# A change to a kernel

A Trainium2 kernel in raw Bass. Each change is traced through the code before it is run; then its result is given, and at the end why.

## The inputs

The reference program's inputs, by name, type and shape:

~~~text
x: float32 [16, 224, 224, 32]
L0_conv_gamma: float32 [32]
L0_conv_beta: float32 [32]
L0_conv_moving_mean: float32 [32]
L0_conv_moving_var: float32 [32]
L1_conv_R_real: float32 [32, 32, 32, 32]
L1_conv_R_imag: float32 [32, 32, 32, 32]
L1_conv_W: float32 [32, 32]
L1_conv_b: float32 [32]
L2_conv_W: float32 [7, 7, 1, 32]
L2_conv_b: float32 [32]
L3_conv_R_real: float32 [32, 32, 64, 64]
L3_conv_R_imag: float32 [32, 32, 64, 64]
~~~

## The kernel

This version passes the check below. Parts that the changes do not touch are left out, as marked.

~~~python
import numpy as np
import concourse.bass as bass
from concourse import mybir
from contextlib import ExitStack
F32 = mybir.dt.float32
ALU = mybir.AluOpType
ACT = mybir.ActivationFunctionType
AX = mybir.AxisListType
H = 224
W = 224
C = 32
G = 16
T = 2
P = 128
ROW0 = (0, H - P)
ONCE = (slice(0, H // 2), slice(P - H // 2, P))
HALF = W // 2
CG = 4
NCG = C // CG
YQ = 28
# ... lines 21 to 37 stand in the diff
    def done(self, instruction):
        instruction.then_inc(self.sem, 1)
        self.k += 1
    def settle(self):
        self.engine.wait_ge(self.sem, self.base + self.k)
# ... lines 43 to 48 left out
def after(engine, sem, count):
    if not isinstance(count, int) or count > 0:
        engine.wait_ge(sem, count)
class Sample:
    def __init__(self, i, off):
# ... lines 54 to 60 stand in the diff
        self.dev = sb(name + "_dev", [rows, segments, G, 2])
        self.var = sb(name + "_var", [P, G])
# ... lines 63 to 65 left out
        self.ab = sb(name + "_ab", [P, 2, G, 2])
    def hand_over(self, dve, steps, last, sem):
        steps.done(last)
        steps.settle()
        dve.tensor_copy(self.bn[:].rearrange("p s g v -> p (s g v)"),
                        self.rows[:].rearrange("p s g v -> p (s g v)")).then_inc(sem, 1)
    def pe_mean(self, pe, st, once, tile_of, sem):
# ... lines 73 to 76 left out
    def dve_deviations(self, dve, steps, st, sem):
# ... lines 78 to 80 left out
        for s in range(self.segments):
            last = dve.tensor_tensor(self.dev[:, s], self.bn[:, s, :, 1:6:3],
                                     self.gm[0:self.nrows].unsqueeze(2).to_broadcast([self.nrows, G, 2]), ALU.subtract)
        steps.done(last)
        steps.settle()
# ... lines 86 to 95 stand in the diff
                             start=(s == 0), stop=(s == self.segments - 1))
        last.then_inc(sem, 1)
    def dve_variance(self, dve, steps, st, sem):
# ... lines 99 to 101 left out
        dve.tensor_scalar(self.var[:], self.t1[:], GN_EPS, None, ALU.add).then_inc(sem, 1)
    def dve_scales(self, dve, steps):
        newton(dve, steps, self.var[:], self.rs[:], self.t1[:], self.t2[:])
        steps.done(dve.scalar_tensor_tensor(out=self.t2[:], in0=self.gm[:], scalar=-1.0, in1=self.rs[:],
                                            op0=ALU.mult, op1=ALU.mult))
# ... lines 107 to 110 left out
    def row(self, k):
# ... lines 112 to 115 left out
    steps.done(dve.scalar_tensor_tensor(out=t2, in0=t1, scalar=-0.5, in1=v, op0=ALU.mult, op1=ALU.mult))
# ... lines 117 to 123 left out
        last = pe.matmul(st[:, 64 + k:65 + k], rows4[0:1, k, :], one[0:1, 0:1], start=True, stop=True)
    last.then_inc(sem, 1)
class Scope(ExitStack):
# ... lines 127 to 129 left out
    def sb(self, name, shape, dtype=F32):
        return self.enter_context(self.nc.sbuf_tensor(self.prefix + name, shape, dtype))
    def ps(self, name, shape):
        return self.enter_context(self.nc.psum_tensor(self.prefix + name, shape, F32))
    def sem(self, name):
        return self.enter_context(self.nc.semaphore(self.prefix + name))
def pass_fractal(nc, B, d, keep):
    UN = NCG * T
    PAIRS = UN // 2
    SLABS = (1, 2, 1, 1, 2, 1, 1, 2, 1, 2, 1)
    GROUPS = (4, 2, 3, 4, 2, 3, 4, 2, 3, 2, 3)
    with Scope(nc, "a_") as z:
        X = z.sb("X", [P, 2, T, W, C])
        H0 = z.sb("H0", [P, 2, WP, CG])
        Hb = z.sb("H", [P, 2, 3, WP, CG])
# ... lines 145 to 151 left out
        once = z.sb("once", [P, T, P])
        ident = z.sb("ident", [P, P])
# ... lines 154 to 156 left out
        setup = z.sb("setup", [P, 8, C])
# ... lines 158 to 166 left out
        cf = z.sb("cf", [P, 2, 2, C])
# ... lines 168 to 173 left out
        PS = z.ps("PS", [P, 8, 512])
# ... lines 175 to 179 left out
        sem = {n: z.sem(n) for n in names}
        x_in = [[z.sem(f"x_in{k}{t}") for t in range(T)] for k in range(2)]
        x1_stored = [z.sem(f"x1_stored{t}") for t in range(T)]
        block = z.enter_context(nc.Block())
# ... lines 184 to 189 left out
        def looped(engine, body, steps=None, per_turn=0):
# ... lines 191 to 201 left out
        def _(sp):
            for dst, src in ((band, d["band"]), (Fr, d["F1"]), (Dc, d["D1bd"]), (once, d["once1"]),
                             (ident, d["ident"])):
                sp.dma_start(dst[:], src).then_inc(sem["const_in"], 16)
            for k, name in enumerate(("gamma", "beta", "mean", "var")):
                sp.dma_start(par4[:, k, :], d[name].rearrange("(a c) -> a c", a=1).to_broadcast([P, C]))\
                  .then_inc(sem["const_in"], 16)
            def load(s, t):
                sp.dma_start(X[:, s.par, t], d["x"][s.e, ROW0[t]:ROW0[t] + P]).then_inc(x_in[s.par][t], 16)
            def finish(s, following):
                for t in range(T):
                    done = NCG * (t + 1)
# ... lines 214 to 241 left out
            pool.memset(half[:], -0.5).then_inc(sem["setup"], 1)
# ... lines 243 to 247 left out
            pool.wait_ge(sem["setup"], 1)
# ... lines 249 to 262 left out
        def _(act):
            def scale(s, u):
# ... lines 265 to 270 left out
                for k in range(0, CG, 2):
                    c = cg * CG + k
                    last = act.activation(H0[:, u % 2, PAD:PAD + W, k:k + 2], X[:, s.par, t, :, c:c + 2], ACT.Relu,
                                          scale=cf[:, s.par, 0, c:c + 1], bias=cf[:, s.par, 1, c:c + 1])
                last.then_inc(sem["xs_ready"], 1)
            def logs(s, u, j):
# ... lines 277 to 282 left out
                b0 = 2 * (j % 2)
                act.activation(out, PS[:, b0:b0 + 2, 0:2 * W], ACT.Ln, bias=eps[:, 0:1]).then_inc(sem["ln_done"], 1)
            def affine(s, u, k):
# ... lines 286 to 291 left out
                last = act.activation(X1[:, u % 4, :, k], L[:, u % 2, 0, :, k], ACT.Identity,
                                      scale=alp[:, 0, c:c + 1], bias=alp[:, 1, c:c + 1])
# ... lines 294 to 315 left out
                               ACT.Copy).then_inc(sem["zev_done"], 1)
# ... lines 317 to 344 left out
            act.wait_ge(sem["setup"], 2)
# ... lines 346 to 366 left out
                after(pe, sem["zev_done"], U(s, u) - 1)
# ... lines 368 to 374 left out
                after(pe, sem["zev_done"], U(s, 2 * w + 2))
# ... lines 376 to 416 left out
            pe.wait_ge(sem["const_in"], 9 * 16)
            pe.wait_ge(sem["setup"], 1)
            looped(pe, body)
        @block.vector
        def _(dve):
            steps = Steps(dve, sem["dve_step"])
            dve.wait_ge(sem["const_in"], 9 * 16)
            dve.wait_ge(sem["setup"], 1)
# ... lines 425 to 435 left out
            dve.tensor_copy(mv[:, 0], mv[:, 1]).then_inc(sem["setup"], 1)
# ... lines 437 to 459 left out
            def add(s, u):
                t, cg = divmod(u, NCG)
                after(dve, sem["z_ready"], U(s, u) + 1)
                for j in range(2):
                    g = 2 * cg + j
                    mine = X1[:, u % 4, :, 2 * j:2 * j + 2]
                    last = dve.scalar_tensor_tensor(out=mine, in0=mine, scalar=1.0,
                                                    in1=X[:, s.par, t, :, 2 * g:2 * g + 2], op0=ALU.mult, op1=ALU.add,
                                                    accum_out=total[:, s.par, t, g:g + 1])
                last.then_inc(sem["x1_ready"], 1)
# ... lines 470 to 515 left out
            def coefficients(s):
                two = [P, 2, C]
# ... lines 518 to 593 left out
def mix_modes(nc, name, B, pairs, d, spec, out, R, acol, bcol, groups=1):
# ... lines 595 to 599 left out
    with Scope(nc, name) as z:
        Rb = z.sb("R", [P, 2, SC, 64])
# ... lines 602 to 605 left out
        PS = z.ps("PS", [P, 8, 512])
# ... lines 607 to 609 left out
        block = z.enter_context(nc.Block())
# ... lines 611 to 632 left out
        def _(dve):
# ... lines 634 to 638 left out
            def prepare(sc, par, i):
                dve.wait_ge(in_[par], i * (16 + 16 * parts) + (16 + 16 * parts))
                for h in range(2):
# ... lines 642 to 644 left out
                    rows = slice(64 * h, 64 * h + 64)
# ... lines 646 to 705 left out
def pass_spectral(nc, B, d, keep):
    NQ = W // 16
    PAIRS = NQ // 2
# ... lines 709 to 711 left out
    RING = 7
    CHUNKS = C // 4
    with Scope(nc, "c_") as z:
        XC = z.sb("XC", [P, RING, 2, 16 * C])
        XO = z.sb("XO", [P, 2, T, NP, C, NY])
        UT = z.sb("UT", [C, 16, 2, 64])
        V = z.sb("V", [P, 2, HALF, C])
# ... lines 719 to 722 left out
        bias = z.sb("bias", [1, C])
        cst = z.sb("cst", [1, B, C])
# ... lines 725 to 734 stand in the diff
                 "xt_ready", "xt_done", "f_ready", "f_done", "st_in", "st_out", "root_in", "root_out",
                 "dve_step", "stored", "pads")
        sem = {n: z.sem(n) for n in names}
        xin = [z.sem(f"xin{k}") for k in range(RING)]
        block = z.enter_context(nc.Block())
        def turns(engine, body, steps=None, per_turn=0):
# ... lines 741 to 749 left out
            body(None, 0, B - 1, None)
# ... lines 751 to 757 stand in the diff
                sp.dma_start(XC[:, n % RING],
                             d["x1"][e, ROW0[t]:ROW0[t] + P].rearrange("r (h q y) c -> r h q (y c)", h=2, q=PAIRS)[:, :, p])\
                  .then_inc(xin[n % RING], 16)
            def store(e, par, piece):
                t, ph = divmod(piece, NP)
                r0 = PADR + t * (H // 2)
                sp.dma_start(d["x2"][e, r0:r0 + H // 2, ph], XO[ONCE[t], par, t, ph]).then_inc(sem["stored"], 16)
# ... lines 765 to 782 left out
        @block.gpsimd
        def _(pool):
            for h in range(2):
# ... lines 786 to 793 stand in the diff
                                   .rearrange("r (k v) -> (r k) v", k=8), zero[0:8 * n, :]).then_inc(sem["pads"], 16)
# ... lines 795 to 799 left out
            def root(e):
                pool.wait_ge(sem["root_in"], e + 1)
                pool.tensor_tensor(st.rs[:], st.var[:], half[:], ALU.pow).then_inc(sem["root_out"], 1)
# ... lines 803 to 811 left out
        def _(pe):
# ... lines 813 to 815 left out
                after(pe, sem["vev_done"], e * CHUNKS + k)
# ... lines 817 to 829 left out
            def row_sums(e, par, n):
                p, t = divmod(n, T)
                after(pe, sem["f_done"], e * UNITS + (n - 1))
                bank = 2 + 2 * (n % 2)
                for h in range(2):
                    rows = slice(64 * h, 64 * h + 64)
# ... lines 836 to 850 left out
                pe.wait_ge(sem["vev_done"], e * CHUNKS + CHUNKS)
# ... lines 852 to 866 left out
            pe.wait_ge(sem["const_in"], 7 * 16)
# ... lines 868 to 882 left out
                   .then_inc(sem["vev_done"], 1)
# ... lines 884 to 902 left out
        @block.vector
# ... lines 904 to 909 stand in the diff
            steps.settle()
            steps.done(dve.tensor_scalar(cst[:], cst[:], float(W), None, ALU.mult))
            steps.settle()
            def modes(e):
                dve.wait_ge(sem["ys_in"], e * 32 + 32)
                dve.tensor_tensor(UT[0:1, 0, 0, 0:C], UT[0:1, 0, 0, 0:C], cst[:, bass.ds(e, 1), :].squeeze(1),
                                  ALU.add).then_inc(sem["ys_ready"], 1)
            def weights(e, par):
                after(dve, sem["f_ready"], e * UNITS - UNITS)
                dve.tensor_scalar(Ws[:, par], Wbd[:], keep.acol1[:, bass.ds(e, 1)], None, ALU.mult)\
# ... lines 920 to 926 stand in the diff
            def scales(prev):
                dve.wait_ge(sem["st_out"], prev * 2 + 2)
                st.dve_variance(dve, steps, ST, sem["root_in"])
# ... lines 930 to 933 left out
            def body(e, par, prev, nxt):
# ... lines 935 to 942 left out
                for n in range(UNITS):
# ... lines 944 to 946 left out
                    if n == 3 and nxt is not None:
# ... lines 948 to 960 stand in the diff
                        if n == 0:
# ... lines 962 to 974 left out
            weights(0, 0)
# ... lines 976 to 1016 stand in the diff
            body(1, 0, True)
# ... lines 1018 to 1024 left out
            body(None, B - 1, False)
        @block.sync
# ... lines 1027 to 1037 stand in the diff
                if e is None:
                    return
                for cg in range(NCG):
                    sp.wait_ge(sem["x3_ready"], e * C + (cg + 1) * CG)
                    if cg < 4:
                        load(e, cg + 4)
                    elif more:
                        load(e + 1, cg - 4)
# ... lines 1046 to 1062 stand in the diff
            pool.memset(one[:], 1.0)
            pool.memset(N2[:], 0.0).then_inc(sem["setup"], 1)
            pool.wait_ge(sem["setup"], 1)
            with pool.Fori(0, B) as e:
                pool.wait_ge(sem["root_in"], e + 1)
                pool.tensor_tensor(st.rs[:], st.var[:], half[:], ALU.pow).then_inc(sem["root_out"], 1)
        @block.tensor
# ... lines 1070 to 1088 stand in the diff
                if quarter == 0:
                    pe.wait_ge(sem["zev_done"], e * NCG + NCG)
# ... lines 1091 to 1097 left out
            def body(e, prev, more):
                for c in range(C):
                    if prev is None and c in BANDS:
                        pe.wait_ge(bands_in[BANDS.index(c)], 16)
# ... lines 1102 to 1118 left out
            pe.wait_ge(sem["const_in"], NCONST * 16)
            pe.wait_ge(sem["setup"], 1)
            turns(pe, body)
        @block.scalar
        def _(act):
            def reload(e, cg):
                after(act, sem["xp_ready"], e * NCG + (cg - 1))
                for t in range(T):
                    act.dma_start(XR[:, cg % 2, t], d["x3"][e, t * R:t * R + R, cg]).then_inc(x3in[cg % 2], 16)
            def by_channel(e, cg):
                act.wait_ge(x3in[cg % 2], e * 128 + (32 * (cg // 2) + 32))
# ... lines 1130 to 1136 stand in the diff
                    after(act, sem["modes_ready"], e * 4)
# ... lines 1138 to 1144 stand in the diff
                k = quarter % 2
                act.wait_ge(sem["modes_ready"], e * 4 + (quarter + 1))
                after(act, mst[k], e * 32 + 16 * (quarter // 2))
# ... lines 1148 to 1159 stand in the diff
                            by_channel(prev, (c - 4) // 3)
                        if 6 <= c <= 27 and c % 3 == 0:
                            keep_rows_done(prev, (c - 6) // 3)
                        if 5 <= c <= 20 and c % 3 == 2:
# ... lines 1164 to 1177 stand in the diff
        @block.vector
        def _(dve):
# ... lines 1180 to 1209 stand in the diff
                    cg, k = divmod(c, CG)
                    if prev is not None:
                        if 5 <= c <= 26 and c % 3 == 2:
                            statistics(prev, (c - 5) // 3)
                        if c == 28:
                            dve.wait_ge(sem["st_out"], prev * 3 + 1)
                            st.dve_deviations(dve, steps, ST, sem["st_in"])
                        if c == 30:
                            dve.wait_ge(sem["st_out"], prev * 3 + 2)
                            st.dve_variance(dve, steps, ST, sem["root_in"])
                        if c == 31:
                            dve.wait_ge(sem["root_out"], prev + 1)
                            st.dve_scales(dve, steps)
                            for j in range(2):
                                last = dve.tensor_copy(rows4[0:1, j].rearrange("p (q c) -> p q c", c=C),
                                                       st.row(j)[0:1].unsqueeze(1).to_broadcast([1, 4, C]))
                            last.then_inc(sem["st_in"], 1)
# ... lines 1227 to 1262 stand in the diff
        sem = {n: z.sem(n) for n in names}
# ... lines 1264 to 1266 left out
        block = z.enter_context(nc.Block())
# ... lines 1268 to 1287 left out
                sp.dma_start(dst[:], src).then_inc(sem["const_in"], 16)
# ... lines 1289 to 1297 left out
        def _(pe):
            def over_columns(e16, par, cp):
                after(pe, sem["vev_done"], e16 + cp)
# ... lines 1301 to 1307 stand in the diff
            def over_rows(e16, cp):
# ... lines 1309 to 1315 stand in the diff
            def pair(i):
# ... lines 1317 to 1325 left out
            pe.wait_ge(sem["const_in"], 32)
# ... lines 1327 to 1329 left out
        @block.scalar
        def _(act):
            def sample(e):
# ... lines 1333 to 1339 stand in the diff
        @block.vector
        def _(dve):
            def pair(i):
                for par in range(2):
                    e16 = i * 32 + 16 * par
                    after(dve, out_[par], i * (32 * STORES))
                    for cp in range(16):
# ... lines 1347 to 1349 left out
                        dve.wait_ge(sem["f_ready"], e16 + (cp + 1))
                        for t in range(T):
# ... lines 1352 to 1358 stand in the diff
            with dve.Fori(1, B // 2) as i:
                pair(i)
        @block.gpsimd
        def _(pool):
            with pool.Fori(0, B // 2) as i:
                for par in range(2):
                    pool.wait_ge(sem["f_done"], i * 32 + (16 * par + 16))
                    for t in range(T):
                        for y0 in range(0, W, W // STORES):
                            pool.dma_start(d["out"][i * 2 + par, t * R:t * R + R, y0:y0 + W // STORES, :],
                                           OUT[:, par, t, y0:y0 + W // STORES, :]).then_inc(out_[par], 16)
            for par in range(2):
                pool.wait_ge(out_[par], (B // 2) * 32 * STORES)
def tables():
    f = np.float64
    x = np.arange(H)
    rows = np.stack([ROW0[t] + np.arange(P) for t in range(T)])
    counts = np.zeros((T, P))
    for t in range(T):
        counts[t, ONCE[t]] = 1
# ... lines 1379 to 1382 left out
    for name, n in (("1", 32), ("3", 64)):
# ... lines 1384 to 1400 left out
        t["G" + name] = inv.reshape(2 * n, T, -1)
    bd = np.zeros((NYQ, YQ, CG, CG, 32))
    for c in range(CG):
# ... lines 1404 to 1421 stand in the diff
    n = Rr.shape[2]
    m = Rr.shape[3]
    re, im = (np.asarray(r).reshape(C, C, 2, n // 2, m).transpose(2, 1, 3, 4, 0) for r in (Rr, Ri))
# ... lines 1425 to 1430 left out
    pass
# ... lines 1432 to 1438 stand in the diff
        pass_fractal(nc, B, d, keep)
        mix_modes(nc, "b1_", B, 512, d, d["spec1"], d["y1"], d["R1"], keep.acol1, keep.bcol1)
# ... lines 1441 to 1445 left out
def kernel(x, L0_conv_gamma, L0_conv_beta, L0_conv_moving_mean, L0_conv_moving_var, L1_conv_R_real, L1_conv_R_imag,
# ... lines 1447 to 1449 left out
    B = x.shape[0]
    arrays = tables()
# ... lines 1452 to 1458 left out
    wbd = np.zeros((P, P), np.float32)
    for k in range(4):
# ... lines 1461 to 1477 stand in the diff
    for name, a in arrays.items():
# ... lines 1479 to 1486 left out
~~~

## The check

Each version is built for the chip and then run in the instruction-level simulator with its race detector on. The run must end, and the outputs must be finite and agree with the reference within bounds. A version can fail by a data race, a semaphore race, a deadlock, NaN or inf, wrong values, a read of memory that it has not written, or a refusal by the build. The simulator fills memory that was never written with NaN and refuses most reads of bytes that still belong to an earlier tile. The race detector takes semaphore waits and drains, with what follows from them, as order. Queue order serves between TensorE's matmuls and transposes, except in the row-tile case below; on another engine it does not order a compute instruction's write after an earlier compute instruction's read, whatever the distance. It also counts as data races, when nothing orders them, two engines on one PSUM bank and 32-partition quadrant, reads included; two matmuls from different row tiles of one tiling mode into one bank and quadrant; and two Pool instructions in which different Q7 cores both read or both write the same 16 partitions, the cores being counted from each operand's start partition. A wait on an engine's compute instruction covers its earlier compute instructions. Most reads of SBUF or PSUM bytes last written under another tensor's name are refused, padding included.

## Change 1, to the kernel above

~~~diff
--- before.py
+++ after.py
@@ -21,17 +21,21 @@
 NYQ = W // YQ
 GN_EPS = 1e-5
 ROWSTAT = 1.0 / (2 * H)
-NP = 4
-NY = W // NP
-NB = 9
-RB = 26
+NP = 6
+NY = -(-W // NP)
+FULL = W // NP
+TAIL = W % NP
+NB = 15
+RB = 15
 PADR = 3
+HR = RB + 2 * PADR
 ROWS2 = RB * NB + 6
 ROWS3 = RB * NB
 PAD = 8
 WP = 240
 SCALES = (16, 8, 2, 4)
 LEVEL = {2: 0, 4: 1, 8: 2}
+SIGMA2 = 2.25
 class Steps:
     def __init__(self, engine, sem):
         self.engine, self.sem, self.base, self.k = engine, sem, 0, 0
@@ -54,7 +58,8 @@
         self.e, self.par, self.use = i * 2 + off, off % 2, i + off // 2
 class GroupStats:
     def __init__(self, sb, name, segments, count, ahead=False, rows=P):
-        self.segments, self.count, self.nrows = segments, count, rows
+        counts = count if isinstance(count, tuple) else (count,)
+        self.segments, self.counts, self.nrows = segments, counts, rows
         self.bn = sb(name + "_bn", [rows, segments, G, 6])
         self.rows = sb(name + "_rows", [rows, segments, G, 6]) if ahead else self.bn
         self.gm = sb(name + "_gm", [P, G])
@@ -86,10 +91,13 @@
         flat = self.dev[:].rearrange("p s g k -> p (s g k)")
         steps.done(dve.tensor_tensor(flat, flat, flat, ALU.mult))
         steps.settle()
-        pairs = self.dev[:].rearrange("p s g k -> p (s g) k")
-        dve.scalar_tensor_tensor(out=pairs, in0=self.bn[:].rearrange("p s g v -> p (s g) v")[:, :, 2:6:3],
-                                 scalar=1.0 / self.count, in1=pairs, op0=ALU.mult,
-                                 op1=ALU.add).then_inc(sem, 1)
+        each = self.segments // len(self.counts)
+        for k, count in enumerate(self.counts):
+            of = slice(k * each, k * each + each)
+            pairs = self.dev[:, of].rearrange("p s g k -> p (s g) k")
+            last = dve.scalar_tensor_tensor(out=pairs, in0=self.bn[:, of].rearrange("p s g v -> p (s g) v")[:, :, 2:6:3],
+                                            scalar=1.0 / count, in1=pairs, op0=ALU.mult, op1=ALU.add)
+        last.then_inc(sem, 1)
     def pe_variance(self, pe, st, once, tile_of, sem):
         for s in range(self.segments):
             last = pe.matmul(st[:, C:2 * C], once[:, tile_of(s), :], self.dev[:, s],
@@ -725,10 +733,10 @@
         zero = z.sb("zero", [P, NP * C * NY // 8])
         Di = z.sb("Di", [C, W])
         Gr = z.sb("G", [P, T, P])
-        once = z.sb("once", [P, T, P])
+        once = z.sb("once", [P, 2 * T, P])
         ident = z.sb("ident", [P, P])
         half = z.sb("half", [P, G])
-        st = GroupStats(z.sb, "st", T, W)
+        st = GroupStats(z.sb, "st", 2 * T, (NP * FULL, TAIL))
         PS = z.ps("PS", [P, 8, 512])
         ST = PS[:, 6, :]
         names = ("const_in", "setup", "cst_in", "ys_in", "ys_ready", "w_ready", "vps_ready", "vev_done",
@@ -751,7 +759,7 @@
         @block.sync
         def _(sp):
             for dst, src in ((Wbd, d["wbd"]), (WT, d["wt"]), (bias, d["b1"]), (Di, d["Di1"]), (Gr, d["G1"]),
-                             (once, d["once1"]), (ident, d["ident"])):
+                             (once, d["once2"]), (ident, d["ident"])):
                 sp.dma_start(dst[:], src).then_inc(sem["const_in"], 16)
             def load(e, n):
                 p, t = divmod(n, T)
@@ -786,8 +794,10 @@
                 pool.dma_start(UT[:, :, h, :], d["y1"][0, h].rearrange("(a b) v -> b a v", b=C))\
                     .then_inc(sem["ys_in"], 16)
             pool.memset(half[:], -0.5).then_inc(sem["setup"], 1)
+            pool.memset(XO[:].rearrange("p k t h c y -> p (k t) (h c) y")[:, :, TAIL * C:, FULL:], 0.0)\
+                .then_inc(sem["setup"], 1)
             pool.memset(zero[:], 0.0).then_inc(sem["setup"], 1)
-            pool.wait_ge(sem["setup"], 2)
+            pool.wait_ge(sem["setup"], 3)
             for r0, n in ((0, PADR), (PADR + H, ROWS2 - PADR - H)):
                 for e in range(B):
                     pool.dma_start(d["x2"][e, r0:r0 + n].rearrange("r p c y -> r (p c y)")
@@ -904,6 +914,7 @@
         def _(dve):
             steps = Steps(dve, sem["dve_step"])
             dve.wait_ge(sem["const_in"], 7 * 16)
+            dve.wait_ge(sem["setup"], 2)
             dve.wait_ge(sem["cst_in"], 1)
             steps.done(dve.tensor_tensor(cst[:], PS[0:1, 5, 0:B * C].rearrange("p (e c) -> p e c", c=C),
                                          bias[:].unsqueeze(1).to_broadcast([1, B, C]), ALU.add))
@@ -920,7 +931,9 @@
                    .then_inc(sem["w_ready"], 1)
             def statistics(par, i):
                 t, g = divmod(i, G)
-                return dve.bn_stats(st.bn[:, t, g, :], XO[:, par, t, :, 2 * g:2 * g + 2, :].rearrange("p k c y -> p k (c y)"))
+                mine = XO[:, par, t, :, 2 * g:2 * g + 2, :]
+                dve.bn_stats(st.bn[:, t, g, :], mine[:, :, :, 0:FULL])
+                return dve.bn_stats(st.bn[:, T + t, g, :], mine[:, 0:TAIL, :, FULL])
             def deviations(prev):
                 dve.wait_ge(sem["st_out"], prev * 2 + 1)
                 st.dve_deviations(dve, steps, ST, sem["st_in"])
@@ -948,13 +961,13 @@
                         modes(nxt)
                     dve.wait_ge(sem["f_ready"], e * UNITS + (n + 1))
                     for h in range(2):
-                        q = p + PAIRS * h
-                        for ph in range(NP):
+                        y0 = HALF * h + 16 * p
+                        for y in range(y0 // NP, (y0 + 15) // NP + 1):
+                            first, end = max(y0, NP * y), min(y0 + 16, NP * y + NP)
+                            cols = slice((first - y0) * C, (end - y0) * C)
                             last = dve.scalar_tensor_tensor(
-                                out=XO[:, par, t, ph, :, 4 * q:4 * q + 4].rearrange("p c y -> p y c"),
-                                in0=PS[:, 2 + 2 * (n % 2) + h, :].rearrange("p (y k c) -> p k y c", c=C, k=NP)[:, ph],
-                                scalar=0.0,
-                                in1=XC[:, n % RING, h].rearrange("p (y k c) -> p k y c", c=C, k=NP)[:, ph],
+                                out=XO[:, par, t, first - NP * y:end - NP * y, :, y].rearrange("p k c -> p (k c)"),
+                                in0=PS[:, 2 + 2 * (n % 2) + h, cols], scalar=0.0, in1=XC[:, n % RING, h, cols],
                                 op0=ALU.max, op1=ALU.add)
                     last.then_inc(sem["f_done"], 1)
                     if prev is not None:
@@ -976,41 +989,45 @@
             turns(dve, body, steps, per_turn=keep.steps_c)
 def pass_conv(nc, B, d, keep):
     R = H // 2
-    NW = NB * NY
+    BANK = ((0, 8), (8, NB))
+    SPARE = P // 2 - 1
+    HALVES = (slice(0, P // 2), slice(P // 2, P))
+    def first_of(ph):
+        return (P // 2) * (ph // 3) + HR * (ph % 3)
     with Scope(nc, "d_") as z:
-        Bd = z.sb("Bd", [P, C * 3, P])
+        Bd = z.sb("Bd", [P, C * 2, P])
         X2 = z.sb("X2", [P, 4, NB, CG, NY])
-        N2 = z.sb("N2", [P, 4, NB, NY + 2])
-        Rl = z.sb("R", [P, 2, NW])
+        N2 = z.sb("N2", [P, 4, NB, NY + 1])
         X3 = z.sb("X3", [P, 2, NB, CG, NY])
         XR = z.sb("XR", [R, 2, T, NP, CG, NY])
-        XP = z.sb("XP", [R, 2, CG, T, NP, NY])
+        XP = z.sb("XP", [R, 2, CG, T, W])
         Zs = z.sb("Zs", [HALF, 2, P * C])
         SO = z.sb("SO", [P, 2, 512])
         Fr = z.sb("F", [R, T, P])
         Dc = z.sb("D", [HALF, 2, 64])
         rowstat = z.sb("rowstat", [R, 1, P])
-        inside = z.sb("inside", [P, 2])
-        b2 = z.sb("b2", [P, C])
+        inside = z.sb("inside", [P, 4 + NB])
+        ab = z.sb("ab", [P, 2, C])
         cf = z.sb("cf", [P, 3, 2, C])
+        rim = z.sb("rim", [P, C, NB])
         half = z.sb("half", [P, G])
         one = z.sb("one", [1, 1])
         rows4 = z.sb("rows4", [1, 2, P])
         st = GroupStats(z.sb, "st", T, W, rows=R)
         PS = z.ps("PS", [P, 8, 512])
         ST = PS[:, 7, :]
-        names = ("const_in", "setup", "n2_ready", "conv_ready", "relu_ready", "x3_ready", "xp_ready",
+        names = ("const_in", "setup", "cf_ready", "n2_ready", "rim_ready", "conv_ready", "x3_ready", "xp_ready",
                  "bn_read", "zps_ready", "zev_done", "modes_ready", "modes_out", "mst0", "mst1", "st_in", "st_out",
                  "root_in", "root_out", "dve_step")
         sem = {n: z.sem(n) for n in names}
         x2in = [z.sem(f"x2in{k}") for k in range(4)]
         x3in, x3out = ([z.sem(f"{s}{k}") for k in range(2)] for s in ("x3in", "x3out"))
         mst = (sem["mst0"], sem["mst1"])
-        NCONST = 5
+        NCONST = 6
         bands_in = [z.sem(f"bands_in{k}") for k in range(2)]
         BANDS = (0, 12, C)
         row, sample2 = NP * C * NY, ROWS2 * NP * C * NY
-        blocks = bass.AP(d["x2"].tensor, 0, [[sample2, B], [C * NY, NP], [row, 32], [RB * row, NB], [1, C * NY]])
+        blocks = bass.AP(d["x2"].tensor, 0, [[sample2, B], [C * NY, NP], [row, HR], [RB * row, NB], [1, C * NY]])
         block = z.enter_context(nc.Block())
         def turns(engine, body, steps=None, per_turn=0):
             body(0, None, True)
@@ -1027,11 +1044,11 @@
         def _(sp):
             def load(e, cg):
                 for ph in range(NP):
-                    sp.dma_start(X2[32 * ph:32 * ph + 32, cg % 4].rearrange("r b c y -> r b (c y)"),
+                    sp.dma_start(X2[first_of(ph):first_of(ph) + HR, cg % 4].rearrange("r b c y -> r b (c y)"),
                                  blocks[e, ph, :, :, cg * CG * NY:(cg + 1) * CG * NY]).then_inc(x2in[cg % 4], 16)
             def store(e, cg):
                 for ph in range(NP):
-                    rows = slice(32 * ph + PADR, 32 * ph + PADR + RB)
+                    rows = slice(first_of(ph) + PADR, first_of(ph) + PADR + RB)
                     sp.dma_start(d["x3"][e, :, cg, ph].rearrange("(b r) c y -> r b (c y)", r=RB),
                                  X3[rows, cg % 2].rearrange("r b c y -> r b (c y)")).then_inc(x3out[cg % 2], 16)
             def body(e, prev, more):
@@ -1046,17 +1063,18 @@
                     store(e, cg)
             for dst, src in ((Fr, d["F3"]), (Dc, d["D3"]), (rowstat, d["rowstat"]), (inside, d["inside"])):
                 sp.dma_start(dst[:], src).then_inc(sem["const_in"], 16)
-            sp.dma_start(b2[:], d["b2"].rearrange("(a c) -> a c", a=1).to_broadcast([P, C])).then_inc(sem["const_in"], 16)
+            for p in (SPARE, P - 1):
+                sp.dma_start(X2[p:p + 1].rearrange("p k b c y -> p (k b c y)"), d["nil"]).then_inc(sem["const_in"], 16)
             load(0, 0)
             bands = Bd[:].rearrange("p n m -> p (n m)")
             for k in range(2):
-                cols = slice(BANDS[k] * 3 * P, BANDS[k + 1] * 3 * P)
+                cols = slice(BANDS[k] * 3 * P, BANDS[k + 1] * 2 * P)
                 sp.dma_start(bands[:, cols], d["bands"][:, cols]).then_inc(bands_in[k], 16)
             for cg in range(1, 4):
                 load(0, cg)
             turns(sp, body)
             for k in range(2):
-                sp.wait_ge(x3out[k], B * 256)
+                sp.wait_ge(x3out[k], B * (64 * NP))
         @block.gpsimd
         def _(pool):
             pool.memset(half[:], -0.5)
@@ -1070,19 +1088,21 @@
         def _(pe):
             def conv(e, c):
                 pe.wait_ge(sem["n2_ready"], e * C + (c + 1))
-                after(pe, sem["relu_ready"], e * C + (c - 1))
-                for s in range(3):
-                    last = pe.matmul(PS[:, c % 2, 0:NW], Bd[:, c * 3 + s, :], N2[:, c % 4, :, s:s + NY],
-                                     start=(s == 0), stop=(s == 2))
+                pe.wait_ge(sem["rim_ready"], e * C + (c + 1))
+                after(pe, sem["x3_ready"], e * C + (c - 1))
+                for s in range(2):
+                    for k, (b0, b1) in enumerate(BANK):
+                        last = pe.matmul(PS[:, 2 * (c % 2) + k, 0:(b1 - b0) * NY], Bd[:, c * 2 + s, :],
+                                         N2[:, c % 4, b0:b1, s:s + NY], start=(s == 0), stop=(s == 1))
                 last.then_inc(sem["conv_ready"], 1)
             def over_rows(e, cg):
                 pe.wait_ge(sem["xp_ready"], e * NCG + (cg + 1))
-                after(pe, sem["zev_done"], e * NCG + (cg - 1))
+                after(pe, sem["zev_done"], e * NCG + cg)
                 for yc in range(2):
                     for k in range(CG):
                         for t in range(T):
-                            last = pe.matmul(PS[0:HALF, 2 + 2 * (cg % 2) + yc, k * P:k * P + P],
-                                             XP[:, cg % 2, k, t, 2 * yc:2 * yc + 2, :].rearrange("p k y -> p (k y)"),
+                            last = pe.matmul(PS[0:HALF, 4 + yc, k * P:k * P + P],
+                                             XP[:, cg % 2, k, t, HALF * yc:HALF * yc + HALF],
                                              Fr[:, t, :], start=(t == 0), stop=(t == T - 1))
                 last.then_inc(sem["zps_ready"], 1)
             def over_columns(e, quarter):
@@ -1130,7 +1150,10 @@
                 after(act, sem["zps_ready"], e * NCG + (cg - 1))
                 after(act, sem["bn_read"], e * NCG + (cg - 1))
                 for t in range(T):
-                    last = act.activation(XP[:, cg % 2, :, t], XR[:, cg % 2, t].rearrange("p k c y -> p c k y"), ACT.Copy)
+                    whole, end = XP[:, cg % 2, :, t, 0:NP * FULL], XP[:, cg % 2, :, t, NP * FULL:W]
+                    act.activation(whole.rearrange("p c (k y) -> p c k y", k=NP),
+                                   XR[:, cg % 2, t, :, :, 0:FULL].rearrange("p k c y -> p c k y"), ACT.Copy)
+                    last = act.activation(end, XR[:, cg % 2, t, 0:TAIL, :, FULL].rearrange("p k c -> p c k"), ACT.Copy)
                 last.then_inc(sem["xp_ready"], 1)
             def keep_rows_done(e, cg):
                 if cg == 0:
@@ -1138,7 +1161,7 @@
                 act.wait_ge(sem["zps_ready"], e * NCG + (cg + 1))
                 for yc in range(2):
                     last = act.activation(Zs[:, yc].rearrange("p (q c) -> p c q", c=C)[:, CG * cg:CG * cg + CG, :],
-                                          PS[0:HALF, 2 + 2 * (cg % 2) + yc, :].rearrange("p (c q) -> p c q", c=CG),
+                                          PS[0:HALF, 4 + yc, :].rearrange("p (c q) -> p c q", c=CG),
                                           ACT.Copy)
                 last.then_inc(sem["zev_done"], 1)
             def keep_modes(e, quarter):
@@ -1148,12 +1171,28 @@
                 act.activation(SO[:, k, :], PS[:, 6, :], ACT.Copy).then_inc(sem["modes_out"], 1)
                 act.wait_ge(sem["modes_out"], e * 4 + (quarter + 1))
                 act.dma_start(d["spec3"][e, :, quarter * 512:quarter * 512 + 512], SO[:, k, :]).then_inc(mst[k], 16)
+            def norm(e, c):
+                cg, k = divmod(c, CG)
+                if c == 0:
+                    after(act, sem["cf_ready"], e + 1)
+                if k == 0:
+                    act.wait_ge(x2in[cg % 4], e * (32 * NP) + 16 * NP * (cg // 4 + 1))
+                after(act, sem["conv_ready"], e * C + (c - 3))
+                for v, b0, b1 in ((1, 0, 1), (2, NB - 1, NB), (0, 1, NB - 1)):
+                    last = act.activation(N2[:, c % 4, b0:b1, 1:1 + FULL], X2[:, cg % 4, b0:b1, k, 0:FULL], ACT.Identity,
+                                          scale=cf[:, v, 0, c:c + 1], bias=cf[:, v, 1, c:c + 1])
+                last.then_inc(sem["n2_ready"], 1)
             def body(e, prev, more):
                 for c in range(C):
+                    if e is not None:
+                        if c + 2 < C:
+                            norm(e, c + 2)
+                        elif more:
+                            norm(e + 1, c + 2 - C)
                     if prev is not None:
                         if c == 1:
                             for k in range(2):
-                                act.wait_ge(x3out[k], prev * 256 + 256)
+                                act.wait_ge(x3out[k], prev * (64 * NP) + 64 * NP)
                             reload(prev, 0)
                             reload(prev, 1)
                         if 4 <= c <= 25 and c % 3 == 1:
@@ -1164,14 +1203,12 @@
                             reload(prev, (c - 5) // 3 + 2)
                         if c >= 29:
                             keep_modes(prev, c - 29)
-                    if e is not None:
-                        act.wait_ge(sem["conv_ready"], e * C + (c + 1))
-                        after(act, sem["x3_ready"], e * C + (c - 1))
-                        act.activation(Rl[:, c % 2], PS[:, c % 2, 0:NW], ACT.Relu, scale=2.25,
-                                       bias=b2[:, c:c + 1]).then_inc(sem["relu_ready"], 1)
                 if prev is not None:
                     keep_modes(prev, 3)
-            act.wait_ge(sem["setup"], 2)
+            act.wait_ge(sem["setup"], 1)
+            act.wait_ge(sem["const_in"], NCONST * 16)
+            norm(0, 0)
+            norm(0, 1)
             turns(act, body)
             for k in range(2):
                 act.wait_ge(mst[k], B * 32)
@@ -1180,30 +1217,48 @@
             steps = Steps(dve, sem["dve_step"])
             dve.wait_ge(sem["const_in"], NCONST * 16)
             dve.wait_ge(sem["setup"], 1)
-            dve.tensor_scalar(b2[:], b2[:], 2.25, None, ALU.mult).then_inc(sem["setup"], 1)
+            steps.done(dve.memset(X3[HALVES[1]].rearrange("p k b c y -> p (k b c) y")[:, :, FULL:], 0.0))
+            steps.settle()
             def factors(e):
-                steps.done(dve.tensor_copy(cf[:, 0].rearrange("p k c -> p (k c)"),
+                steps.done(dve.tensor_copy(ab[:].rearrange("p k c -> p (k c)"),
                                            keep.ab2[:, bass.ds(e, 1), :].squeeze(1)))
                 steps.settle()
-                for k in range(2):
-                    last = dve.tensor_scalar(cf[:, 1 + k], cf[:, 0], inside[:, k:k + 1], None, ALU.mult)
-                steps.done(last)
+                steps.done(dve.tensor_tensor(rim[:], ab[:, 1].unsqueeze(2).to_broadcast([P, C, NB]),
+                                             inside[:, 4:4 + NB].unsqueeze(1).to_broadcast([P, C, NB]), ALU.mult))
+                for v in range(3):
+                    dve.tensor_scalar(cf[:, v, 0], ab[:, 0], inside[:, v:v + 1], None, ALU.mult)
+                    last = dve.tensor_scalar(cf[:, v, 1], ab[:, 1], inside[:, v:v + 1], inside[:, 3:4], ALU.mult, ALU.add)
+                last.then_inc(sem["cf_ready"], 1)
                 steps.settle()
-            def norm(e, c):
+                steps.done(dve.tensor_scalar(rim[:], rim[:], inside[:, 3:4], None, ALU.add))
+                steps.settle()
+                after(dve, sem["cf_ready"], e + 1)
+            def norm_rim(e, c):
                 cg, k = divmod(c, CG)
                 if k == 0:
-                    dve.wait_ge(x2in[cg % 4], e * 128 + (64 * (cg // 4) + 64))
+                    dve.wait_ge(x2in[cg % 4], e * (32 * NP) + 16 * NP * (cg // 4 + 1))
                 after(dve, sem["conv_ready"], e * C + (c - 3))
-                for v, b0, b1 in ((1, 0, 1), (2, NB - 1, NB), (0, 1, NB - 1)):
-                    last = dve.tensor_scalar(N2[:, c % 4, b0:b1, 1:1 + NY], X2[:, cg % 4, b0:b1, k, :],
-                                             cf[:, v, 0, c:c + 1], cf[:, v, 1, c:c + 1], ALU.mult, ALU.add)
-                last.then_inc(sem["n2_ready"], 1)
+                dve.scalar_tensor_tensor(out=N2[:, c % 4, :, 1 + FULL], in0=X2[:, cg % 4, :, k, FULL],
+                                         scalar=cf[:, 0, 0, c:c + 1], in1=rim[:, c, :], op0=ALU.mult,
+                                         op1=ALU.add).then_inc(sem["rim_ready"], 1)
+            def add(e, c):
+                cg, k = divmod(c, CG)
+                if k == 0:
+                    after(dve, x3out[cg % 2], e * (64 * NP) + (16 * NP) * (cg // 2))
+                dve.wait_ge(sem["conv_ready"], e * C + (c + 1))
+                for h, rows in enumerate(HALVES):
+                    for bank, (b0, b1) in enumerate(BANK):
+                        conv = PS[rows, 2 * (c % 2) + bank, 0:(b1 - b0) * NY].rearrange("p (b y) -> p b y", y=NY)
+                        last = dve.scalar_tensor_tensor(out=X3[rows, cg % 2, b0:b1, k, 0:NY - h], in0=conv[:, :, h:],
+                                                        scalar=0.0, in1=X2[rows, cg % 4, b0:b1, k, 0:NY - h],
+                                                        op0=ALU.max, op1=ALU.add)
+                last.then_inc(sem["x3_ready"], 1)
             def statistics(e, cg):
                 dve.wait_ge(sem["xp_ready"], e * NCG + (cg + 1))
                 for j in range(CG // 2):
                     for t in range(T):
                         last = dve.bn_stats(st.rows[:, t, cg * CG // 2 + j, :],
-                                            XP[:, cg % 2, 2 * j:2 * j + 2, t].rearrange("p c k y -> p c (k y)"))
+                                            XP[:, cg % 2, 2 * j:2 * j + 2, t])
                 last.then_inc(sem["bn_read"], 1)
             def body(e, prev, more):
                 for c in range(C):
@@ -1227,36 +1282,33 @@
                     if e is None:
                         continue
                     if c + 2 < C:
-                        norm(e, c + 2)
+                        norm_rim(e, c + 2)
                     elif more:
                         if c + 2 == C:
                             dve.wait_ge(sem["n2_ready"], e * C + C)
                             factors(e + 1)
-                        norm(e + 1, c + 2 - C)
-                    if k == 0:
-                        after(dve, x3out[cg % 2], e * 256 + 64 * (cg // 2))
-                    dve.wait_ge(sem["relu_ready"], e * C + (c + 1))
-                    dve.tensor_tensor(X3[:, cg % 2, :, k, :], Rl[:, c % 2].rearrange("p (b y) -> p b y", y=NY),
-                                      X2[:, cg % 4, :, k, :], ALU.add).then_inc(sem["x3_ready"], 1)
+                        norm_rim(e + 1, c + 2 - C)
+                    add(e, c)
                 if prev is not None:
                     dve.wait_ge(sem["st_out"], prev * 3 + 3)
                     steps.done(dve.tensor_copy(keep.acol3[:, bass.ds(prev, 1)], ST[:, 64:65]))
                     steps.done(dve.tensor_copy(keep.bcol3[:, bass.ds(prev, 1)], ST[:, 65:66]))
             factors(0)
-            norm(0, 0)
-            norm(0, 1)
+            norm_rim(0, 0)
+            norm_rim(0, 1)
             turns(dve, body, steps, per_turn=keep.steps_d)
 def pass_inverse(nc, B, d, keep):
     R = H // 2
     LG = 8
     NLG = C // LG
     STORES = 4
+    WY = NP * NY
     with Scope(nc, "e_") as z:
         X3 = z.sb("X3", [R, NLG, T, LG // CG, NP, CG, NY])
-        OUT = z.sb("OUT", [R, 2, T, W, C])
+        OUT = z.sb("OUT", [R, 2, T, WY, C])
         UT = z.sb("UT", [P, 2, 32, 2, 32])
-        V = z.sb("V", [P, 4, 2, W])
-        Di = z.sb("Di", [P, W])
+        V = z.sb("V", [P, 4, 2, WY])
+        Di = z.sb("Di", [P, WY])
         Gr = z.sb("G", [P, T, R])
         PS = z.ps("PS", [P, 8, 512])
         names = ("const_in", "vps_ready", "vev_done", "f_ready", "f_done", "out0", "out1")
@@ -1301,7 +1353,7 @@
                 for two in range(2):
                     for k in range(2):
                         half = slice(64 * k, 64 * k + 64)
-                        last = pe.matmul(PS[:, 2 * two + k, 0:W],
+                        last = pe.matmul(PS[:, 2 * two + k, 0:WY],
                                          UT[half, par].rearrange("b a h (q c) -> b (a h q) c", c=C // 2)[:, :, cp + two],
                                          Di[half, :], start=True, stop=True)
                 last.then_inc(sem["vps_ready"], 2)
@@ -1309,7 +1361,7 @@
                 pe.wait_ge(sem["vev_done"], e16 + (cp + 1))
                 after(pe, sem["f_done"], e16 + (cp - 1))
                 for t in range(T):
-                    last = pe.matmul(PS[0:R, 4 + 2 * (cp % 2) + t, 0:2 * W], Gr[:, t, :],
+                    last = pe.matmul(PS[0:R, 4 + 2 * (cp % 2) + t, 0:2 * WY], Gr[:, t, :],
                                      V[:, cp % 4].rearrange("p k y -> p (k y)"),
                                      start=True, stop=True)
                 last.then_inc(sem["f_ready"], 1)
@@ -1333,7 +1385,7 @@
                 for cp in range(16):
                     act.wait_ge(sem["vps_ready"], e * 16 + (cp + 1))
                     after(act, sem["f_ready"], e * 16 + (cp - 3))
-                    act.activation(V[:, cp % 4], PS[:, 2 * (cp % 2):2 * (cp % 2) + 2, 0:W], ACT.Copy).then_inc(sem["vev_done"], 1)
+                    act.activation(V[:, cp % 4], PS[:, 2 * (cp % 2):2 * (cp % 2) + 2, 0:WY], ACT.Copy).then_inc(sem["vev_done"], 1)
             sample(0)
             with act.Fori(1, B) as e:
                 sample(e)
@@ -1352,7 +1404,7 @@
                             for c in range(2):
                                 last = dve.tensor_tensor(
                                     OUT[:, par, t, :, 2 * cp + c].rearrange("p (y k) -> p k y", k=NP),
-                                    PS[0:R, 4 + 2 * (cp % 2) + t, c * W:c * W + W].rearrange("p (k y) -> p k y", k=NP),
+                                    PS[0:R, 4 + 2 * (cp % 2) + t, c * WY:c * WY + WY].rearrange("p (k y) -> p k y", k=NP),
                                     X3[:, lg, t, k // 2, :, 2 * (k % 2) + c, :], ALU.add)
                         last.then_inc(sem["f_done"], 1)
             pair(0)
@@ -1404,18 +1456,29 @@
         bd[:, :, c, c, :] = t["Di1"].T.reshape(NYQ, YQ, 32)
     t["D1bd"] = bd.reshape(NYQ, YQ * CG, CG * 32).transpose(1, 0, 2)
     del t["D1"]
-    by_phase = np.arange(W).reshape(NY, NP).T.reshape(-1)
+    by_phase = np.concatenate([np.arange(NP * FULL).reshape(FULL, NP).T.reshape(-1), np.arange(NP * FULL, W)])
     t["D3"] = t["Di3"].T[by_phase].reshape(2, HALF, 64).transpose(1, 0, 2)
-    t["Di3"] = t["Di3"][:, by_phase]
+    padded = np.concatenate([t["Di3"], np.zeros((64, NP * NY - W))], 1)
+    t["Di3"] = padded.reshape(64, NY, NP).transpose(0, 2, 1).reshape(64, NP * NY)
     t["Di3"] = np.concatenate([t["Di3"]] * 2, 0)
     t["G1"] = np.concatenate([t["G1"]] * 2, 0)
     t["F3"] = t["F3all"]
     del t["F3all"]
-    block = np.arange(NB)[None, :] * RB - PADR + np.tile(np.arange(32), NP)[:, None]
-    t["inside"] = ((block >= 0) & (block < H))[:, [0, NB - 1]]
+    row = np.full(P, -H)
+    phase = np.full(P, NP)
+    for ph in range(NP):
+        first = (P // 2) * (ph // 3) + HR * (ph % 3)
+        row[first:first + HR], phase[first:first + HR] = np.arange(HR), ph
+    block = np.arange(NB)[None, :] * RB - PADR + row[:, None]
+    rows_in = (block >= 0) & (block < H)
+    spare = np.arange(P) == P // 2 - 1
+    t["inside"] = SIGMA2 * np.concatenate([(phase < NP)[:, None], rows_in[:, [0, NB - 1]], spare[:, None],
+                                           rows_in & (phase < TAIL)[:, None]], 1)
+    t["nil"] = np.zeros((1, 4 * NB * CG * NY))
     t["rowstat"] = np.full((H // 2, 1, P), ROWSTAT)
     once = np.broadcast_to(counts.T[:, :, None] * ROWSTAT, (P, T, P))
     t["once1"] = once
+    t["once2"] = np.concatenate([once * (NP * FULL / W), once * (TAIL / W)], 1)
     t["ident"] = np.eye(P)
     return {key: np.ascontiguousarray(v, dtype=np.float32) for key, v in t.items()}
 def mixing(Rr, Ri):
@@ -1432,7 +1495,7 @@
 def program(nc, B, d):
     with Scope(nc, "k_") as z:
         keep = Keep()
-        keep.steps_a, keep.steps_c, keep.steps_d = 228, 11, 14
+        keep.steps_a, keep.steps_c, keep.steps_d = 228, 11, 15
         keep.acol1, keep.bcol1 = z.sb("acol1", [P, B]), z.sb("bcol1", [P, B])
         keep.acol3, keep.bcol3 = z.sb("acol3", [P, B]), z.sb("bcol3", [P, B])
         keep.ab2 = z.sb("ab2", [P, B, 2 * C])
@@ -1461,17 +1524,19 @@
         wbd[k * C:k * C + C, k * C:k * C + C] = wt
     arrays["wbd"] = wbd
     arrays["b1"] = np.asarray(L1_conv_b).reshape(1, C)
-    arrays["b2"] = np.asarray(L2_conv_b)
     w2 = np.asarray(L2_conv_W)[:, :, 0, :]
-    bands = np.zeros((NP, 32, C, 3, NP, 32), np.float32)
-    for dx in range(7):
-        m = np.arange(3, 3 + RB)
-        for pin in range(NP):
-            for pout in range(NP):
-                for s in range(3):
-                    dy = 4 * (s - 1) + pin - pout + 3
+    bands = np.zeros((P, C, 2, P), np.float32)
+    m = np.arange(PADR, PADR + RB)
+    for pin in range(NP):
+        rows_in = (P // 2) * (pin // 3) + HR * (pin % 3) + m
+        for pout in range(NP):
+            rows_out = (P // 2) * (pout // 3) + HR * (pout % 3) + m
+            for s in range(2):
+                dy = NP * (s - 1) + pin - (pout - NP * (pout // 3)) + 3
+                for dx in range(7):
                     if 0 <= dy < 7:
-                        bands[pin, m + dx - 3, :, s, pout, m] = w2[dx, dy][None]
+                        bands[rows_in + dx - 3, :, s, rows_out] = w2[dx, dy][None]
+            bands[P // 2 - 1, :, 1, rows_out] = np.asarray(L2_conv_b)[None]
     arrays["bands"] = bands.reshape(P, -1)
     nc = bacc.Bacc("TRN2", target_bir_lowering=False, num_devices=1, dynamic_dma_scratch_size=4096)
     d = {}
~~~

### Trace

1. Inventory, in diff order.
 - Constants: NP 4→6, NY=38, FULL=37, TAIL=2, NB=15, RB=15, HR=21, SIGMA2.
 - `GroupStats`: tuple of counts, per-part variance.
 - Pass c: `once` [P,4,P], `st` with 4 segments, `once2`, a third `setup` increment, a DVE wait on it, split `bn_stats`, new add loop into XO.
 - Pass d buffers: Bd [P,64,128], N2 width 39, XP [R,2,CG,T,W], `inside` [P,19], `ab`, `rim`; Rl and b2 go. Semaphores `cf_ready` and `rim_ready` come, `relu_ready` goes.
 - Pass d transfers: six loads/stores per group, `nil` rows, band load slices, `x3out` counts.
 - Pass d compute: conv in banks 0-3 with two shifts, over_rows in banks 4-5, ACT `norm`, DVE `factors`, `norm_rim`, `add`.
 - Pass e: widths W→WY=228.
 - Host: tables, bands, steps_d 15.

2. Variance counts. A full segment holds 6*2*37 = 444 elements, 222 even and 222 odd, and the count is NP*FULL = 222. The tail holds 2*2 = 4, two of each parity, and the count is 2. `once2` weights them 222/224 and 2/224. `each` = 4//2 = 2 matches the segment order t, T+t. Consistent.

3. Pass c setup. Pool increments `setup` for half, XO and zero. The DVE wait at 2 and the Pool wait at 3 cover what they need. The memset takes (h c) from 64 on, y 37: phases 2..5, column 37, the columns past W. The DVE never writes those.

4. Pass c add loop. For y0=0, y = 0,1,2; the last trip has y0=208, y=34..37, with y=37 giving first=222, end=224, k 0:2. Merging k and c is legal because k's step is 32*38 and c's is 38. All 16 columns per half are covered once.

5. Pass c space: XO 2*2*6*32*38*4 = 116736, XC 28672, V 28672, UT 8192, zero 3648, once 2048. The growth is small and some lines are left out, so no total is formed. Pass e: X3 58368 + OUT 116736 + UT 16384 + V 7296 + Di 912 + Gr 896 = 200592, against about 212992 usable per the Trainium skill's SBUF page; 12 KiB stays for `keep`.

6. Pass d partition layout. Phases start at 0, 21, 42, 64, 85, 106; rows 63 and 127 are spare and filled from `nil`. In `inside`, spare row 63 has scale 0 and bias 2.25, and weight row 63 at s=1 carries b2. For pout 0..2 the taps reach from -3 to +3 within shifts 0 and 1. For pout 3..5 the output sits one column later, which `conv[:, :, h:]` and width NY-h undo. Bank widths are 8*38=304 and 7*38=266, both below 512.

7. Does `factors(e+1)` overwrite `rim` or `cf` under a reader? At c=30 DVE waits n2_ready e*C+32, which covers ACT's last `norm`. The first copy goes to `ab`, and its `steps.settle()` covers the DVE's own earlier `norm_rim(e,31)`. The later settle covers the first rim write before the second one reads it. Step count: one more `done`, 14→15. This closes.

8. Does ACT `norm(e+1,0)` deadlock against DVE? It waits cf_ready e+2. DVE needs n2_ready e*C+32, which ACT issued at c=29. DVE's add(29) needs conv 29, whose inputs are issued already. No cycle. N2 slot reuse: norm c waits conv_ready c-3, the count after conv c-4. PSUM reuse: conv c waits x3_ready c-1, the count after add c-2. Banks 4-5 are single now and `zev_done` at e*NCG+cg matches that.

9. Counts in pass d: x2in gets 6*16=96 per group, two groups per slot, 192 = 32*NP. x3out gets 96*4 = 384 = 64*NP. const_in: four plus two `nil` transfers = 6 = NCONST.

10. Band load: who writes all of Bd? Conv c reads `Bd[:, c * 2 + s, :]`, flat columns 256c to 256c+255, 0..8191 in all. The load is `cols = slice(BANDS[k] * 3 * P, BANDS[k + 1] * 2 * P)`.
 - k=0: start 0, end 12*2*128 = 3072.
 - k=1: start 12*3*128 = 4608, end 32*2*128 = 8192.
 Columns 3072..4607 are in neither slice. They are the weights of c = 12..17.

11. Could another instruction write that gap? Bd is written only by these two DMAs among the printed lines; the Pool memsets shown are half, one and N2. `pe.wait_ge(bands_in[BANDS.index(c)], 16)` at c=12 passes on the second DMA's completion, which did not touch channel 12. At c=0..11 the weights are right. At c=12, s=0, the matmul takes `Bd[:, 24, :]`, columns 3072..3199, never written under the name Bd. The bytes are either never-written NaN or left by an earlier pass's tensor; a read of either kind is refused. No schedule avoids it.

12. Remaining places. over_rows slices XP at HALF*yc, 112 wide, and `by_phase` orders 222 phase-major then 2 tail columns, as XP is filled. The X3 memset covers phases 3..5 column 37, which `add` skips, so stores read written bytes. In pass e 2*WY=456 fits a bank, and the padded Di3 has zeros past W.

13. Weighing. Buffers, counts and waits elsewhere close. The slice that kept the factor 3 at its start and took 2 at its end leaves 1536 columns of Bd unwritten, read with certainty by sample 0's conv of channel 12. Passes a to c, ahead of it, show no fault. The forecast is a refused read of unwritten memory at that matmul.

Verdict before the run: it reads memory that it has not written, or goes out of bounds (chance of passing: 2 in 100).

### Result

The version read memory that it had not written, or went out of bounds.

~~~text
RuntimeError: Attempt to read data for sbuf tensor d_Bd (id: 81) accessed memory that's potentially conflicting with
  - c_XC (line 139, 
~~~

## Trying a fix

Step 10 found this fault: `Bd` columns 3072 to 4607 are loaded by neither transfer. The message names that tensor, `d_Bd` (id: 81), and the earlier owner of the bytes, `c_XC` (line 139, where it is cut). The slice's start needs the factor 2.

~~~diff
--- before.py
+++ after.py
@@ -1069,5 +1069,5 @@
             bands = Bd[:].rearrange("p n m -> p (n m)")
             for k in range(2):
-                cols = slice(BANDS[k] * 3 * P, BANDS[k + 1] * 2 * P)
+                cols = slice(BANDS[k] * 2 * P, BANDS[k + 1] * 2 * P)
                 sp.dma_start(bands[:, cols], d["bands"][:, cols]).then_inc(bands_in[k], 16)
             for cg in range(1, 4):
~~~

The slices become 0 to 3071 and 3072 to 8191, so all 8192 columns are loaded once, and the wait at channel 12 covers its weights. No count, wait or buffer size changes. The risk is a second fault behind the refused read, in the later channels of pass d or in pass e. The printed counts and shapes there agree, so a pass is likely. Chance of passing: 90 in 100.

The patched version passed the check.

The run passed, so passes d and e show no second fault behind the refused read. What the run tested is the simulator's check; the patched version was not run on a chip. The patch cures the fault: every weight column of `Bd` is now loaded, still by two transfers, of which the second is wider, and under the same waits. It gives up neither an overlap nor a part of the change, and no other printed place needs mending.

## Why change 1 failed

The deciding rule is the check's: most reads of SBUF or PSUM bytes last written under another tensor's name are refused, this matmul's read of its weights among them. A completed transfer does not vouch for columns that no transfer wrote, so the wait on `bands_in` could not supply the missing weights.

In the kernel before the change both factors were 3 and `Bd` held `C * 3` blocks, so the two slices met.

A chip would be harmed too (not run): by the code, the six channels 12 to 17 would be convolved with leftover bytes.

The trace in hindsight. Steps 10 and 11 decided it and hold. Step 11 left open whether the bytes were never written or an earlier pass's; the result settles it as an earlier pass's. That channel 12 is the first reader follows from the code, as the message does not give the instruction. Step 11 rested on printed lines for there being no other writer of `Bd`, and the passing run of the patched version fits that.

Step 5 formed no total for pass c because lines are left out. The trace named no second fault, and the run showed none.

To carry over. When a change alters how a buffer is laid out and its load is split into slices, compute both ends of every slice and check that every column that is read has been written before the read, by one of the slices or by another instruction.
